# Hybrid block of recurrent, attention, state-space and routed layers

A Trainium2 kernel in raw Bass, and a series of changes to it. Each change is traced through the code, then its result is given.

The kernel keeps the activations in `X`, with `G` = 4 groups of `C` = 32 channels on the 128 partitions, and takes them through a sequence of layers. PE, ScalarE and VectorE each run their own instruction stream, and named semaphores in `s` order the hand-overs, while a `Chain` orders steps within one engine. The two recurrences take 256 steps: `bank_fill` places inputs in a PSUM bank, a step matmul adds the state term, and ScalarE writes the next state. `norm_tensor`, `norm_scalar` and `norm_vector` share the channel normalisation, with 1/sigma formed as `Exp` of -0.5 times `Ln`. Attention, gated state-space and routed layers follow, with PSUM banks reused under semaphore waits.

## The inputs

The reference program's inputs, by name, type and shape:

~~~text
x: float32 [16, 32, 16, 16]
L0_conv_A: float32 [16, 16]
L0_conv_Bm: float32 [16, 64]
L0_conv_Cm: float32 [64, 16]
L0_conv_D: float32 [64]
L0_conv_W_in: float32 [64, 32]
L0_conv_b_in: float32 [64]
L0_conv_W_out: float32 [32, 64]
L0_conv_b_out: float32 [32]
L0_conv_gamma: float32 [32]
L0_conv_beta: float32 [32]
L1_conv_w1: float32 [16, 32]
L1_conv_b1: float32 [16]
L1_conv_a1: float32 []
L1_conv_w2: float32 [16, 32]
L1_conv_b2: float32 [16]
L1_conv_a2: float32 []
L1_conv_wa: float32 [32, 32]
L1_conv_ba: float32 [32]
L1_conv_aa: float32 []
L2_attn_wq: float32 [32, 32]
L2_attn_wk: float32 [32, 32]
L2_attn_wv: float32 [32, 32]
L2_attn_wo: float32 [32, 32]
L2_attn_lora_A_q: float32 [8, 32]
L2_attn_lora_B_q: float32 [32, 8]
L2_attn_lora_A_k: float32 [8, 32]
L2_attn_lora_B_k: float32 [32, 8]
L2_attn_lora_A_v: float32 [8, 32]
L2_attn_lora_B_v: float32 [32, 8]
L2_ffn_W: float32 [32, 32]
L2_ffn_V: float32 [32, 32]
L2_ffn_gamma: float32 [32]
L2_ffn_beta: float32 [32]
L3_attn_fwd_in_proj: float32 [32, 164]
L3_attn_fwd_conv_w: float32 [96, 4]
L3_attn_fwd_conv_b: float32 [96]
L3_attn_fwd_A_log: float32 [4]
L3_attn_fwd_dt_bias: float32 [4]
L3_attn_fwd_D: float32 [4]
L3_attn_fwd_norm_w: float32 [64]
L3_attn_fwd_out_proj: float32 [64, 32]
L3_attn_bwd_in_proj: float32 [32, 164]
L3_attn_bwd_conv_w: float32 [96, 4]
L3_attn_bwd_conv_b: float32 [96]
L3_attn_bwd_A_log: float32 [4]
L3_attn_bwd_dt_bias: float32 [4]
L3_attn_bwd_D: float32 [4]
L3_attn_bwd_norm_w: float32 [64]
L3_attn_bwd_out_proj: float32 [64, 32]
L3_ffn_ffn_w1: float32 [33, 19, 32, 128]
L3_ffn_ffn_b1: float32 [33, 19, 128]
L3_ffn_ffn_w2: float32 [33, 19, 128, 32]
L3_ffn_ffn_b2: float32 [33, 19, 32]
L3_ffn_wq: float32 [33, 19, 32, 32]
L3_ffn_wk: float32 [33, 19, 32, 32]
L3_ffn_wv: float32 [33, 19, 32, 32]
L3_ffn_wo: float32 [33, 19, 32, 32]
L3_ffn_attn_mask: bool [33, 19]
L3_ffn_ffn_mask: bool [33, 19]
~~~

## The kernel

This version passes the check below. Parts that the changes do not touch are left out, as marked.

~~~python
from contextlib import ExitStack
import numpy as np
import concourse.bass as bass
from concourse import mybir
ALU = mybir.AluOpType
ACT = mybir.ActivationFunctionType
F32 = mybir.dt.float32
BF16 = mybir.dt.bfloat16
U32 = mybir.dt.uint32
I32 = mybir.dt.int32
AX = mybir.AxisListType.X
P = 128
B, C, T = 16, 32, 256
G = P // C
J = B // G
N = J * T
HALF = N // 2
TT = T // P
HEADS = 4
HD = C // HEADS
E2 = 2 * C
NS = 16
PH = E2 // HEADS
K = 4
NB, NOPS, HID = 33, 19, 128
ARENA = 29696
STATES = B * (T + 1)
BANKS = 8
STEP_BANK = HALF // B
assert BANKS * STEP_BANK == T
UNITS = 3 * B
STEPS = (4, 3, 3)
assert np.prod(STEPS) >= NB
EPS = 1e-5
MASKED = -1e30
ROWS = 2 * G * HEADS
EXP_LN = "natural_log_exp_and_others"
WEIGHTS = [
    ("ident", P), ("centre", P), ("avg_by_group", G), ("block", P), ("eps", 1), ("one", 1),
    ("L0_W_in", P), ("L0_BmT", P), ("L0_AT", P), ("L0_Cm", P), ("L0_W_outT", P),
    ("L0_D", 1), ("L0_b_in", 1), ("L0_W_inT", E2), ("L0_beta", 1), ("L0_gamma", 1), ("L0_b_out", 1),
    ("L1_w1T", P), ("L1_w2T", P), ("L1_waT", P),
    ("L1_b1", 1), ("L1_b2", 1), ("L1_ba", 1), ("L1_a1", 1), ("L1_a2", 1), ("L1_aa", 1),
# ... lines 44 to 51 left out
for _d in ("fwd", "bwd"):
    WEIGHTS += [(f"{_d}_proj", E2 + 2 * NS), (f"{_d}_taps", E2 + 2 * NS), (f"{_d}_z", 2 * P), (f"{_d}_bx", 1),
                (f"{_d}_bB", 1), (f"{_d}_bC", 1), (f"{_d}_D", 1), (f"{_d}_norm", 1), (f"{_d}_out", 2 * C)]
COL = {}
NW = 0
# ... lines 57 to 59 left out
CONSTS = [("identb", P), ("zeros", P), ("mask_above", P), ("mask_below", P), ("zeros2", P)]
CCOL = {}
NC = 0
# ... lines 63 to 65 left out
def hybrid_block(nc, x, weights, consts, w1, b1, w2, b2, wq, wk, wv, wo, attn_mask, ffn_mask, out):
    with ExitStack() as ctx:
        def sb(name, shape, dt=F32):
            return ctx.enter_context(nc.sbuf_tensor(name, shape, dt))
        class Signals(dict):
            def __missing__(self, what):
                self[what] = ctx.enter_context(nc.semaphore("s_" + what.replace(" ", "_")))
                return self[what]
        s = Signals()
        class Chain:
            def __init__(self, eng, sem):
                self.eng, self.sem, self.n = eng, sem, 0
            def __call__(self, ins):
                self.n += 1
                ins.then_inc(self.sem, 1)
                self.eng.wait_ge(self.sem, self.n)
        ps = ctx.enter_context(nc.psum_tensor("ps", [P, 8, HALF], F32))
        wsb = sb("wsb", [P, NW])
        csb = sb("csb", [P, NC], BF16)
        def W(name, rows=P):
            at, w = COL[name]
            return wsb[0:rows, at:at + w]
        def CB(name, rows=P):
            at, w = CCOL[name]
            return csb[0:rows, at:at + w]
        def CB_pair(first, second):
            assert CCOL[first][0] + CCOL[first][1] == CCOL[second][0]
            return csb[:, CCOL[first][0]:CCOL[second][0] + CCOL[second][1]]
        def banks(a, b):
            return ps[:, a:b, :].rearrange("p a b -> p (a b)")
        X = sb("X", [P, N])
# ... lines 97 to 119 left out
            def __init__(self):
                self.at = 0
            def __call__(self, *dims):
                n = int(np.prod(dims))
                v = arena[:, self.at:self.at + n]
                self.at += n
                assert self.at <= ARENA - STATES
                names = " ".join("abcd"[:len(dims)])
                if len(dims) == 1:
                    return v
                return v.rearrange(f"p ({names}) -> p {names}", **dict(zip("abcd", dims)))
# ... lines 131 to 171 left out
        Xj = X[:].rearrange("p (j t) -> p j t", j=J)
        def halves(t):
            return [t[:, h * HALF:(h + 1) * HALF] for h in range(2)]
        def norm_tensor(pe, n):
            for h in range(2):
                pe.wait_ge(s["X ready"], n + 1)
                nc.tensor.matmul(ps[:, h, :], W("centre"), halves(X)[h], start=True, stop=True).then_inc(s["centred"], 1)
            for h in range(2):
                pe.wait_ge(s["squares"], 2 * n + h + 1)
                nc.tensor.matmul(ps[:, 6 + h, :], W("block"), halves(sq)[h], start=True, stop=True).then_inc(s["variance"], 1)
        def norm_vector(dve, n):
            for h in range(2):
                dve.wait_ge(s["1/sigma"], 2 * n + h + 1)
                nc.vector.tensor_tensor(halves(xn)[h], halves(sq)[h], ps[:, h, :], ALU.mult).then_inc(s["normalised"], 1)
        def norm_scalar(act, n):
            act.preload_act_table_set(EXP_LN)
            for h in range(2):
                act.wait_ge(s["centred"], 2 * n + h + 1)
                nc.scalar.activation(halves(sq)[h], ps[:, h, :], ACT.Square, scale=C ** -0.5).then_inc(s["squares"], 1)
            for h in range(2):
                act.wait_ge(s["variance"], 2 * n + h + 1)
                nc.scalar.activation(halves(sq)[h], ps[:, 6 + h, :], ACT.Ln, bias=W("eps")).then_inc(s["log variance"], 1)
                act.wait_ge(s["log variance"], 2 * n + h + 1)
                nc.scalar.activation(halves(sq)[h], halves(sq)[h], ACT.Exp, scale=-0.5).then_inc(s["1/sigma"], 1)
        xnj = xn[:].rearrange("p (j t) -> p j t", j=J)
        def fills(n, k, g):
            return G * (BANKS * n + k) + g
        def bank_fill(pe, n, k, g, rows, w_in):
            group = slice(C * g, C * (g + 1))
            if g > 0:
                pe.wait_ge(s["bank filled"], fills(n, k, g))
            nc.tensor.matmul(ps[0:rows, k, g * P:(g + 1) * P], w_in[group, C * g:C * g + rows],
                             xnj[group, :, STEP_BANK * k:STEP_BANK * (k + 1)], start=(g == 0), stop=True, skip_group_check=True)\
                .then_inc(s["bank filled"], 1)
        def bank_out(k, g, rows, w_out):
            mm = nc.tensor.matmul(ps[C * g:C * g + C, k, 0:P], w_out, states[0:rows, g, :, STEP_BANK * k + 1:STEP_BANK * (k + 1) + 1],
                                  start=True, stop=True)
            if g == G - 1:
                mm.then_inc(s["bank out"], 1)
        def step_columns(k, rows, t):
            return ps[0:rows, k, :].rearrange("p (b t) -> p b t", t=STEP_BANK)[:, :, t]
        def recur_tensor(pe, n, rows, w_in, w_state, w_out):
            for t in range(T):
                k, r = t // STEP_BANK, t % STEP_BANK
                if r == 0 and n == 0:
                    pe.wait_ge(s["bank biased"], k + 1)
                if r == 0 and n == 1:
                    pe.wait_ge(s["bank filled"], fills(n, k, G))
                if t > 0:
                    pe.wait_ge(s["state"], n * T + t)
                nc.tensor.matmul(step_columns(k, rows, r), w_state, states[0:rows, :, :, t].rearrange("p g j -> p (g j)"),
                                 start=False, stop=True, skip_group_check=True).then_inc(s["pre-state"], 1)
                if k > 0 and r in (4, 7, 10, 13):
                    bank_out(k - 1, (r - 4) // 3, rows, w_out)
                if k < BANKS - 1 and r in (17, 20, 23, 26):
                    if n == 0 and k + 1 == 6 and r == 17:
                        pe.wait_ge(s["L0 skip added"], 2)
                    if n == 1 and STEP_BANK * (k + 1) == P and r == 17:
                        pe.wait_ge(s["F input"], 2)
                    bank_fill(pe, n, k + 1, (r - 17) // 3, rows, w_in)
            pe.wait_ge(s["state"], (n + 1) * T)
            for g in range(G):
                bank_out(BANKS - 1, g, rows, w_out)
        def recur_scalar(act, n, rows, func):
            for t in range(T):
                act.wait_ge(s["pre-state"], n * T + t + 1)
                nc.scalar.activation(states[0:rows, :, :, t + 1].rearrange("p g j -> p (g j)"),
                                     step_columns(t // STEP_BANK, rows, t % STEP_BANK), func).then_inc(s["state"], 1)
        def add_bank_out(dve, n, k):
            dve.wait_ge(s["bank out"], BANKS * n + k + 1)
            cols = Xj[:, :, STEP_BANK * k:STEP_BANK * (k + 1)]
            return nc.vector.tensor_tensor(cols, cols, ps[:, k, 0:P].rearrange("p (j t) -> p j t", j=J), ALU.add)
        def gate(dve, link, d, j):
            dve.wait_ge(s["M products"], 3 * B * d + 12 * (j + 1))
            link(nc.vector.scalar_tensor_tensor(yg[:, j, :], xf[:, j, :], W(("fwd", "bwd")[d] + "_D"), ps[:, 6 + j % 2, :],
                                                ALU.mult, ALU.add))
            dve.wait_ge(s["M z"], 4 * (d + 1))
            nc.vector.tensor_tensor(yg[:, j, :], yg[:, j, :], zf[:, j, :], ALU.mult).then_inc(s["M y"], 1)
        def decay_part(link, d, part):
            rows, dst = cs[ROWS * d:ROWS * (d + 1), :, :], c3[ROWS * part:ROWS * (part + 1), :, :]
            link(nc.vector.tensor_copy(dst, rows))
            if part < 2:
                link(nc.vector.tensor_tensor(rows, rows, dst, ALU.subtract))
        def decay_operand(d, k):
            sums = c3[:, :, 1 - d:1 - d + T]
            if k < G:
                return nc.vector.tensor_scalar(key_side[d][k // 2][:, k % 2, :].rearrange("p (j t) -> p j t", j=J), sums,
                                               W("key_rows")[:, k:k + 1], W("query_ones")[:, k:k + 1], ALU.mult, ALU.add)
            h = k - G
            return nc.vector.tensor_scalar(query_side[d][:, h, :].rearrange("p (j t) -> p j t", j=J), sums,
                                           W("query_rows")[:, h:h + 1], W("key_minus_ones")[:, h:h + 1], ALU.mult, ALU.add)
# ... lines 263 to 314 left out
        M_BLOCKS = (((0, 0), (0, 1), (1, 1)), ((0, 0), (1, 0), (1, 1)))
# ... lines 316 to 332 left out
            def attention(i, op, n):
                for m, w in enumerate((wq, wk, wv, wo)):
                    sp.dma_start(w4[:, m, :], w[bass.ds(i, 1), bass.ds(op, 1), :, :].rearrange("a b c d -> (a b) c d")
                                 .to_broadcast([G, C, C])).then_inc(s["R attention weights"], 16)
            def feed_forward(i, op, n, step):
                at = (bass.ds(i, 1), bass.ds(op, 1))
                sp.dma_start(w1s, w1[at[0], at[1], :, :].rearrange("a b c d -> (a b) c d").to_broadcast([G, C, HID]))\
                    .then_inc(s["R first weights"], 16)
                sp.wait_ge(s["R ffn written"], n * 2)
                sp.dma_start(b1s, b1[at[0], at[1], :].rearrange("a b (c d) -> (a b c) d", d=1)).then_inc(s["R ffn weights"], 16)
                sp.dma_start(w2s, w2[at[0], at[1], :, :].rearrange("a b c d -> (a b c) d")).then_inc(s["R ffn weights"], 16)
                sp.dma_start(b2s, b2[at[0], at[1], :].rearrange("a b (c d) -> (a b) c d", d=1).to_broadcast([G, C, 1]))\
                    .then_inc(s["R ffn weights"], 16)
# ... lines 346 to 350 left out
        def _(pe):
# ... lines 352 to 354 left out
            nc.tensor.matmul(ps[0:E2, 5, 0:1], W("L0_W_inT", C), W("L0_beta", C), start=True, stop=True).then_inc(s["L0 folds"], 1)
            pe.wait_ge(s["L0 z bias"], 1)
            nc.tensor.matmul(ps[:, 4, 2 * P:3 * P], W("L0_W_in", E2), d_wout[:], start=True, stop=True)
            nc.tensor.matmul(ps[:, 5, 2:3], W("L0_BmT", E2), z_b[:], start=True, stop=True)
            nc.tensor.matmul(ps[:, 5, 1:2], d_wout[:], z_b[:], start=True, stop=True).then_inc(s["L0 folds"], 1)
            norm_tensor(pe, 0)
            pe.wait_ge(s["L0 weights"], 1)
            pe.wait_ge(s["normalised"], 2)
            for g in range(G):
                bank_fill(pe, 0, 0, g, NS, u_w[:])
            for h in range(2):
                nc.tensor.matmul(ps[:, 6 + h, :], g2[:], halves(xn)[h], start=True, stop=True).then_inc(s["L0 skip"], 1)
            recur_tensor(pe, 0, NS, u_w[:], W("L0_AT", NS)[:, 0:NS], g1[0:NS, 0:C])
            pe.wait_ge(s["weights loaded"], 16)
            for i, w in enumerate("qkv"):
                mm = nc.tensor.matmul(ps[:, 0, i * P:(i + 1) * P], W("L2_A_" + w, HD), W(f"L2_B_{w}T", HD), start=True, stop=True)
            mm.then_inc(s["lora products"], 1)
            pe.wait_ge(s["gn done"], 1)
            for i, w in enumerate(("L1_w2T", "L1_w1T", "L1_waT")):
                for h in range(2):
                    nc.tensor.matmul(ps[:, 2 * i + h, :], W(w), halves(xn)[h], start=True, stop=True).then_inc(s["L1 proj"], 1)
            queries = pm[:, 1, :].rearrange("p (j t) -> p j t", j=J)
            pe.wait_ge(s["L1 prelu"], 2)
# ... lines 378 to 431 left out
            for u in range(UNITS + 5):
                if u < UNITS:
                    b, part = u // 3, u % 3
                    j, g = b // G, b % G
                    if b < G and part == 0:
                        pe.wait_ge(s["L2 keys"] if g % 2 else s["L2 keys scalar"], g // 2 + 1)
                    if u >= 3:
                        pe.wait_ge(s["L2 exp"], u - 2)
# ... lines 440 to 462 left out
                if u >= 5 and (u - 5) % 3 == 0 and (u - 5) // 3 < B:
# ... lines 464 to 468 left out
                    for qt, kt in ((0, 0), (1, 0), (1, 1)):
                        for h in range(HEADS):
                            part, c0 = (0, h * P) if qt == 0 else (1 + h // 2, (h % 2) * T + kt * P)
                            mm = nc.tensor.matmul(ps[C * h:C * h + C, 6 + b % 2, qt * P:(qt + 1) * P],
                                                  vt[:, j * TT + kt, C * g:C * g + C], prob6[:, (3 * b + part) % 6, c0:c0 + P],
                                                  start=(kt == 0), stop=(kt == qt))
                    mm.then_inc(s["L2 pv"], 1)
                if u >= 7 and (u - 7) % 3 == 0:
                    b = (u - 7) // 3
                    pe.wait_ge(s["L2 attended"], b + 1)
                    nc.tensor.matmul(ps[C * (b % G):C * (b % G) + C, 6 + b % 2, T:2 * T], W("L2_wo_by_head"),
                                     oat[:, (b % G) * T:(b % G + 1) * T], start=True, stop=True).then_inc(s["L2 out"], 1)
            norm_tensor(pe, 2)
            pe.wait_ge(s["normalised"], 6)
            for h in range(2):
                nc.tensor.matmul(ps[:, 4 + h, :], W("F_WT"), halves(xn)[h], start=True, stop=True).then_inc(s["F proj"], 1)
            pe.wait_ge(s["F row stats"], 1)
            nc.tensor.matmul(ps[:, 6, 0:2], W("avg_g"), fst[:, 0:2], start=True, stop=True).then_inc(s["F stats"], 1)
            pe.wait_ge(s["F input"], 1)
            for g in range(G):
                bank_fill(pe, 1, 0, g, C, W("ident"))
            recur_tensor(pe, 1, C, W("ident"), W("F_VT", C)[:, 0:C], W("ident", C)[:, 0:C])
            norm_tensor(pe, 3)
            pe.wait_ge(s["normalised"], 8)
            for h in range(2):
                mm = nc.tensor.matmul(ps[0:2 * ROWS, 4 + h, :], W("M_dtW"), halves(xn)[h], start=True, stop=True)
            mm.then_inc(s["M dt proj"], 1)
            def project_x(d):
                off = (K - 1) * d
                for gp in range(2):
                    for h in range(2):
                        for gl in range(2):
                            mm = nc.tensor.matmul(ps[E2 * gl:E2 * (gl + 1), 2 * gp + h, :], wx[:, d, :],
                                                  xs[:, 2 * h:2 * h + 2, 2 * gp + gl, off:off + T], start=True, stop=True)
                        mm.then_inc(s["M x proj"], 1)
            def project_z(d):
                for gp in range(2):
                    for h in range(2):
                        nc.tensor.matmul(ps[:, 2 * gp + h, :], W(("fwd", "bwd")[d] + "_z")[:, gp * P:(gp + 1) * P], halves(xn)[h],
                                         start=True, stop=True).then_inc(s["M z proj"], 1)
            def project_out(d):
                pe.wait_ge(s["M squares"], J * (d + 1))
                for bank, lhs, rhs, done in ((4, W("avg_e"), zf, s["M mean squares"]), (6, wout[:, d, :], yg, s["M out"])):
                    for h in range(2):
                        for gp in range(2):
                            mm = nc.tensor.matmul(ps[2 * C * gp:2 * C * (gp + 1), bank + h, :], lhs,
                                                  rhs[:, 2 * h:2 * h + 2, gp * T:(gp + 1) * T], start=True, stop=True)
                        mm.then_inc(done, 1)
# ... lines 517 to 526 left out
            for d in range(2):
# ... lines 528 to 540 left out
                for i in range(2):
                    if d == 1:
                        pe.wait_ge(s["M mean squares saved"] if i == 0 else s["M out saved"], 2 if i == 0 else 1)
                    elif i == 1:
                        pe.wait_ge(s["M dt by token"], 1)
# ... lines 546 to 661 left out
            def feed_forward(i, op, n, step):
                for k in range(2 * G):
                    if k >= 4:
                        done = s["R relu scalar"] if k % 2 == 0 else s["R relu vector"]
                        pe.wait_ge(done, n * 4 + (k - 4) // 2 + 1)
                    if k < G:
                        pe.wait_ge(s["R first weights spread"], n * G + (k + 1))
                    nc.tensor.matmul(ps[:, k % 4, :], w1z[:, k % G, :], halves(xn)[k // G], start=True, stop=True)\
                        .then_inc(s["R hidden"], 1)
                    if k in (5, 7):
                        h = (k - 5) // 2
                        pe.wait_ge(s["R ffn weights"], n * 48 + 48)
                        for name in ("R relu scalar", "R relu vector"):
                            pe.wait_ge(s[name], n * 4 + (2 * h + 2))
                        for g in range(G):
                            nc.tensor.matmul(ps[C * g:C * g + C, 4 + h, :], w2s, hidden[:, G * h + g, :], start=True, stop=True)\
                                .then_inc(s["R ffn out"], 1)
            routed("tensor", pe, attention, feed_forward)
        @block.scalar
        def _(act):
            norm_scalar(act, 0)
            act.preload_act_table(ACT.Tanh)
            recur_scalar(act, 0, NS, ACT.Tanh)
            act.preload_act_table_set(EXP_LN)
            act.wait_ge(s["gn stats"], 1)
            nc.scalar.activation(rstd[:], mv[:, :, 1], ACT.Ln, bias=W("eps")).then_inc(s["gn log"], 1)
            act.wait_ge(s["gn log"], 1)
            nc.scalar.activation(rstd[:], rstd[:], ACT.Exp, scale=-0.5).then_inc(s["gn sigma"], 1)
            for i, bias in enumerate(("L1_b2", "L1_b1", "L1_ba")):
                act.wait_ge(s["L1 proj"], 2 * i + 2)
                nc.scalar.activation(pr[:, i, :], ps[:, 2 * i:2 * i + 2, :].rearrange("p a b -> p (a b)"), ACT.Identity,
                                     bias=W(bias)).then_inc(s["L1 biased"], 1)
            for b in range(B + 2):
                if b < B:
                    act.wait_ge(s["L1 minus max"], b + 1)
                    if b >= 3:
                        act.wait_ge(s["L1 turned"], b - 2)
                    for qt in range(TT):
                        ins = nc.scalar.activation(by_query1[:, b % 3, qt * T:(qt + 1) * T], ps[:, b % 3, qt * T:(qt + 1) * T], ACT.Exp,
                                                   bias=softmax1[:, b % 3, 1, qt:qt + 1], accum_out=softmax1[:, b % 3, 2, qt:qt + 1])
                    ins.then_inc(s["L1 exp"], 1)
                if b == 1:
# ... lines 704 to 713 left out
            def keys_scalar(g):
                for h in range(HEADS):
                    gh = g * HEADS + h
                    ins = nc.scalar.activation(kz[:, gh, :, :].rearrange("p j t -> p (j t)"), qk[:, 1, :], ACT.Copy,
                                               scale=W("head_mask")[:, gh:gh + 1])
                ins.then_inc(s["L2 keys scalar"], 1)
            keys_scalar(0)
            act.wait_ge(s["L2 proj"], 5)
            nc.scalar.activation(vt[:].rearrange("p a b -> p (a b)"), banks(0, 2), ACT.Copy).then_inc(s["L2 values by token"], 1)
            for u in range(UNITS + 2):
                if u == 1:
                    keys_scalar(2)
                if u < UNITS:
                    heads, width = (HEADS, P) if u % 3 == 0 else (2, T)
                    act.wait_ge(s["L2 minus max"], u + 1)
                    if u >= 3:
                        act.wait_ge(s["L2 turned"], u - 2)
                    for h in range(heads):
                        ins = nc.scalar.activation(by_query[:, u % 3, h * width:(h + 1) * width],
                                                   ps[:, u % 3, h * width:(h + 1) * width], ACT.Exp,
                                                   bias=softmax[:, u % 3, 1, h:h + 1], scale=HD ** -0.5,
                                                   accum_out=softmax[:, u % 3, 2, h:h + 1])
                    ins.then_inc(s["L2 exp"], 1)
                if u >= 2:
                    v = u - 2
                    act.wait_ge(s["L2 turned"], v + 1)
                    if v >= 6:
                        act.wait_ge(s["L2 pv"], v // 3 - 1)
                    nc.scalar.activation(prob6[:, v % 6, :], ps[:, 3 + v % 3, :], ACT.Copy).then_inc(s["L2 turned saved"], 1)
            norm_scalar(act, 2)
            act.wait_ge(s["F variance"], 1)
            nc.scalar.activation(fst[:, 3:4], fst[:, 3:4], ACT.Ln, bias=W("eps")).then_inc(s["F log"], 1)
            act.wait_ge(s["F log"], 1)
            nc.scalar.activation(fst[:, 3:4], fst[:, 3:4], ACT.Exp, scale=-0.5).then_inc(s["F sigma"], 1)
            act.preload_act_table(ACT.Sigmoid)
            recur_scalar(act, 1, C, ACT.Sigmoid)
            norm_scalar(act, 3)
            rows = 2 * ROWS
            act.wait_ge(s["M dt steps"], 1)
            nc.scalar.activation(drow[0:rows, 1, :], drow[0:rows, 1, :], ACT.Exp).then_inc(s["M dt exp"], 1)
            nc.scalar.activation(fst[0:rows, 4:5], W("M_A_log", rows), ACT.Exp).then_inc(s["M dt exp"], 1)
            act.wait_ge(s["M dt exp"], 1)
            nc.scalar.activation(drow[0:rows, 1, :], drow[0:rows, 1, :], ACT.Ln, bias=W("one", rows)).then_inc(s["M dt log"], 1)
            act.preload_act_table(ACT.Silu)
            def gates(d):
                for k in range(4):
                    gp, h = k // 2, k % 2
                    act.wait_ge(s["M z proj"], 4 * d + k + 1)
                    nc.scalar.activation(zf[:, 2 * h:2 * h + 2, gp * T:(gp + 1) * T],
                                         ps[:, k, :].rearrange("p (j t) -> p j t", j=2), ACT.Silu).then_inc(s["M z"], 1)
            def sigmas(d):
                for h in range(2):
                    act.wait_ge(s["M mean squares"], 2 * d + h + 1)
                    nc.scalar.activation(halves(oat)[h], halves(oat)[h] if d == 0 else ps[:, 4 + h, :], ACT.Ln, bias=W("eps"))\
                        .then_inc(s["M log"], 1)
                    act.wait_ge(s["M log"], 2 * d + h + 1)
                    nc.scalar.activation(halves(oat)[h], halves(oat)[h], ACT.Exp, scale=-0.5).then_inc(s["M sigma"], 1)
            def squares(d, j):
                act.wait_ge(s["M y"], J * d + j + 1)
                nc.scalar.activation(zf[:, j, :], yg[:, j, :], ACT.Square).then_inc(s["M squares"], 1)
            gates(0)
            for d in range(2):
                name = ("fwd", "bwd")[d]
                if d == 1:
                    act.wait_ge(s["M y"], J)
                for k in range(4):
                    gp, h = k // 2, k % 2
                    act.wait_ge(s["M x proj"], 4 * d + k + 1)
                    nc.scalar.activation(xf[:, 2 * h:2 * h + 2, gp * T:(gp + 1) * T],
                                         ps[:, k, :].rearrange("p (j t) -> p j t", j=2), ACT.Silu, bias=W(name + "_bx"))\
                        .then_inc(s["M x"], 1)
                if d == 0:
                    act.wait_ge(s["M dt turned"], 1)
                    nc.scalar.activation(dtt.rearrange("p a b -> p (a b)"), ps[:, 6, :], ACT.Copy).then_inc(s["M dt by token"], 1)
                if d == 1:
                    for h in range(2):
                        act.wait_ge(s["M mean squares"], h + 1)
                        nc.scalar.activation(halves(oat)[h], ps[:, 4 + h, :], ACT.Copy).then_inc(s["M mean squares saved"], 1)
                act.wait_ge(s["M bc"], 2 * d + 1)
                nc.scalar.activation(bp, banks(4, 6), ACT.Silu, bias=W(name + "_bB")).then_inc(s["M B"], 1)
                act.wait_ge(s["M bc"], 2 * d + 2)
                nc.scalar.activation(cp, banks(6, 8), ACT.Silu, bias=W(name + "_bC")).then_inc(s["M C"], 1)
                if d == 1:
                    gates(1)
                act.preload_act_table_set(EXP_LN)
                for n in range(3 * B):
                    count = 3 * B * d + n
                    act.wait_ge(s["M exponent"], count + 1)
                    if count >= 3:
                        act.wait_ge(s["M gram"], count - 2)
                    nc.scalar.activation(decay[:, n % 3, :], ps[:, n % 4, :], ACT.Exp).then_inc(s["M decay"], 1)
                    if n % 12 == 6 and n > 12:
                        squares(d, n // 12 - 1)
                    if d == 1 and n == 2:
                        act.wait_ge(s["M mean squares saved"], 2)
                        sigmas(0)
                squares(d, J - 1)
                if d == 0:
                    act.preload_act_table(ACT.Silu)
            act.wait_ge(s["M forward added"], 1)
            sigmas(1)
            norm_scalar(act, 4)
            def attention(i, op, n):
                for m, dst in enumerate((rq[:, 0, :], rq[:, 1, :], oat[:])):
                    act.wait_ge(s["R proj"], n * 3 + (m + 1))
                    nc.scalar.activation(dst, banks(2 * m, 2 * m + 2), ACT.Copy).then_inc(s["R copied"], 1)
                act.wait_ge(s["R values turned"], n + 1)
                nc.scalar.activation(vt[:].rearrange("p a b -> p (a b)"), banks(6, 8), ACT.Copy).then_inc(s["R values by token"], 1)
                for b in range(B):
                    act.wait_ge(s["R scores T"], n * B + (b + 1))
                    if b >= 2:
                        act.wait_ge(s["R pv"], n * B + (b - 1))
                    nc.scalar.activation(prob[:, b % 2, 0:HALF], ps[:, b % 4, :], ACT.Exp, scale=C ** -0.5).then_inc(s["R exp"], 1)
            def feed_forward(i, op, n, step):
                act.wait_ge(s["R ffn weights"], n * 48 + 48)
                for k in range(0, 2 * G, 2):
                    act.wait_ge(s["R hidden"], n * 8 + (k + 1))
                    nc.scalar.activation(hidden[:, k, :], ps[:, k % 4, :], ACT.Relu, bias=b1s).then_inc(s["R relu scalar"], 1)
            routed("scalar", act, attention, feed_forward)
        @block.vector
        def _(dve):
# ... lines 835 to 841 left out
            dve.wait_ge(s["L0 d_wout"], 2)
            nc.vector.scalar_tensor_tensor(u_w[:], ps[:, 4, 0:P], W("L0_gamma"), W("block"), ALU.mult, ALU.mult)
            nc.vector.tensor_tensor(g1[:], W("block"), ps[:, 4, P:2 * P], ALU.mult).then_inc(s["L0 z bias"], 1)
            dve.wait_ge(s["L0 folds"], 2)
            nc.vector.scalar_tensor_tensor(g2[:], ps[:, 4, 2 * P:3 * P], W("L0_gamma"), W("block"), ALU.mult, ALU.mult)
            nc.vector.tensor_copy(u_b[:], ps[:, 5, 2:3])
            nc.vector.tensor_tensor(o_b[:], W("L0_b_out"), ps[:, 5, 1:2], ALU.add).then_inc(s["L0 weights"], 1)
            norm_vector(dve, 0)
            def bias_bank(k):
                dve.wait_ge(s["bank filled"], fills(0, k, G))
                nc.vector.tensor_scalar(ps[0:NS, k, :], ps[0:NS, k, :], u_b[0:NS], None, ALU.add).then_inc(s["bank biased"], 1)
            bias_bank(0)
            for h in range(2):
                dve.wait_ge(s["L0 skip"], h + 1)
                nc.vector.scalar_tensor_tensor(halves(X)[h], ps[:, 6 + h, :], o_b[:], halves(X)[h], ALU.add, ALU.add)\
                    .then_inc(s["L0 skip added"], 1)
            dve.wait_ge(s["L0 skip added"], 2)
# ... lines 859 to 867 left out
            link(nc.vector.tensor_copy(acting[:], flags.rearrange("p n o -> p (n o)")))
            for k in range(BANKS):
                if k > 0:
                    add_bank_out(dve, 0, k - 1)
                if 0 < k < BANKS - 1:
                    bias_bank(k + 1)
            link(add_bank_out(dve, 0, BANKS - 1))
            for j in range(J):
                ins = nc.vector.bn_stats(bn6[:, j, :], Xj[:, j, :])
            link(ins)
            for j in range(J):
                ins = nc.vector.bn_aggr(mv[:, j, :], bn6[:, j, :])
            ins.then_inc(s["gn stats"], 1)
            dve.wait_ge(s["lora products"], 1)
            link(nc.vector.tensor_copy(lora[:].rearrange("p a b -> p (a b)"), ps[:, 0, 0:3 * P]))
            dve.wait_ge(s["gn sigma"], 1)
            for j in range(J):
                ins = nc.vector.tensor_scalar(xn[:, j * T:(j + 1) * T], Xj[:, j, :], mv[:, j, 0:1], rstd[:, j:j + 1],
                                              ALU.subtract, ALU.mult)
            ins.then_inc(s["gn done"], 1)
            for i, w in enumerate("qkv"):
                link(nc.vector.scalar_tensor_tensor(wqkv[:, i, :], lora[:, i, :], 2.0,
                                                    W("block"), ALU.mult, ALU.mult))
                link(nc.vector.tensor_tensor(wqkv[:, i, :], wqkv[:, i, :], W(f"L2_w{w}T"), ALU.add))
# ... lines 892 to 897 left out
            def prelu(i, slope):
                dve.wait_ge(s["L1 biased"], i + 1)
                link(nc.vector.tensor_scalar(pm[:, i, :], pr[:, i, :], 0.0, W(slope), ALU.min, ALU.mult))
                nc.vector.scalar_tensor_tensor(pm[:, i, :], pr[:, i, :], 0.0, pm[:, i, :], ALU.max, ALU.add)\
                    .then_inc(s["L1 prelu"], 1)
# ... lines 903 to 939 left out
            def keys_vector(g):
                for h in range(HEADS):
                    gh = g * HEADS + h
                    ins = nc.vector.tensor_scalar(kz[:, gh, :, :].rearrange("p j t -> p (j t)"), qk[:, 1, :],
                                                  W("head_mask")[:, gh:gh + 1], None, ALU.mult)
                ins.then_inc(s["L2 keys"], 1)
            for u in range(UNITS + 6):
# ... lines 947 to 966 left out
                if u >= 6 and (u - 6) % 3 == 0 and (u - 6) // 3 < B:
                    b = (u - 6) // 3
                    dve.wait_ge(s["L2 pv"], b + 1)
                    if b >= G:
                        dve.wait_ge(s["L2 out"], b - G + 1)
                    nc.vector.tensor_copy(oat[:, (b % G) * T:(b % G + 1) * T], ps[:, 6 + b % 2, 0:T]).then_inc(s["L2 attended"], 1)
                if u >= 8 and (u - 8) % 3 == 0:
                    b = (u - 8) // 3
                    dve.wait_ge(s["L2 out"], b + 1)
                    rows = X[C * (b % G):C * (b % G) + C, (b // G) * T:(b // G + 1) * T]
                    ins = nc.vector.tensor_tensor(rows, rows, ps[C * (b % G):C * (b % G) + C, 6 + b % 2, T:2 * T], ALU.add)
                    ins.then_inc(s["L2 added"] if b < B - 1 else s["X ready"], 1)
            norm_vector(dve, 2)
            for h in range(2):
# ... lines 981 to 988 left out
            link(nc.vector.tensor_tensor(fst[:, 4:5], fst[:, 2:3], fst[:, 2:3], ALU.mult))
            nc.vector.tensor_tensor(fst[:, 3:4], fst[:, 3:4], fst[:, 4:5], ALU.subtract).then_inc(s["F variance"], 1)
            dve.wait_ge(s["F sigma"], 1)
            link(nc.vector.tensor_tensor(fst[:, 5:6], fst[:, 3:4], W("F_gamma"), ALU.mult))
            link(nc.vector.tensor_tensor(fst[:, 6:7], fst[:, 2:3], fst[:, 5:6], ALU.mult))
# ... lines 994 to 1018 left out
            nc.vector.scalar_tensor_tensor(drow[0:rows, 1, :], drow[0:rows, 0, :], -1.0, drow[0:rows, 0, :], ALU.mult, ALU.min)\
                .then_inc(s["M dt steps"], 1)
            dve.wait_ge(s["M dt log"], 1)
            nc.vector.scalar_tensor_tensor(drow[0:rows, 3, :], drow[0:rows, 0, :], 0.0, drow[0:rows, 1, :], ALU.max, ALU.add)\
                .then_inc(s["M dt"], 1)
# ... lines 1024 to 1038 left out
            for d, name in enumerate(("fwd", "bwd")):
# ... lines 1040 to 1043 left out
                def times_dt(q):
                    dve.wait_ge(s["M x turned"], 4 * d + q + 1)
                    for i in range(2):
                        ins = nc.vector.tensor_tensor(
                            xdt[:, 2 * q:2 * q + 2].rearrange("p a g (q i) e -> p a (g q) (i e)", i=2)
                            [:, :, :, i * (C + PH):i * (C + PH) + PH],
                            ps[:, q, :].rearrange("p (a r e) -> p a r e", a=2, e=2 * PH)[:, :, :, i * PH:(i + 1) * PH],
                            dtt[:, 2 * q:2 * q + 2, :].rearrange("p a (r i) -> p a r i", i=2)
                            [:, :, d * ROWS // 2:d * ROWS // 2 + 2 * G, i:i + 1].to_broadcast([P, 2, 2 * G, PH]), ALU.mult)
                    return ins
                def split_b(g):
                    nc.vector.tensor_scalar(bz[:, g, :, :].rearrange("p j t -> p (j t)"), bp, W("group_mask")[:, g:g + 1],
                                            None, ALU.mult).then_inc(s["M B split"], 1)
# ... lines 1057 to 1062 left out
                for n in range(3 * B):
# ... lines 1064 to 1084 left out
                    if d == 1 and n % 12 == 8:
                        dve.wait_ge(s["M sigma"], 2)
                        cols = slice((n // 12) * T, (n // 12 + 1) * T)
                        link(nc.vector.tensor_tensor(projected[:, cols], projected[:, cols], oat[:, cols], ALU.mult))
# ... lines 1089 to 1092 left out
            for h in range(2):
                dve.wait_ge(s["M sigma"], 2 + h + 1)
                dve.wait_ge(s["M out"], 2 + h + 1)
                link(nc.vector.tensor_tensor(halves(oat)[h], halves(oat)[h], ps[:, 6 + h, :], ALU.mult))
# ... lines 1097 to 1101 left out
            def pick(n):
                nc.vector.transpose(h0[:], xn[0:C, 0:C]).then_inc(picks, 1)
                dve.wait_ge(picks, n * 3 + 1)
                dve.sem_inc(s["vector pick step"], 1)
                nc.vector.max(best[:], h0[0:1, 0:NOPS]).then_inc(picks, 1)
                dve.wait_ge(picks, n * 3 + 2)
                dve.sem_inc(s["vector pick step"], 1)
                nc.vector.max_index(op_at[:], best[:], h0[0:1, 0:NOPS]).then_inc(picks, 1)
                dve.wait_ge(picks, n * 3 + 3)
                nc.vector.memset(h0[0:1, 0:1], 0.0).then_inc(s["op picked"], 1)
            def attention(i, op, n):
# ... lines 1113 to 1133 left out
                for h in range(2):
                    dve.wait_ge(s["R pv"], n * B + B // 2 * (h + 1))
                    cols = slice(h * HALF, (h + 1) * HALF)
                    nc.vector.reciprocal(den[:, cols], banks(6, 8)[:, cols]).then_inc(s["R reciprocal"], 1)
                    dve.wait_ge(s["R reciprocal"], n * 2 + (h + 1))
                    ins = nc.vector.tensor_tensor(oat[:, cols], den[:, cols], banks(4, 6)[:, cols], ALU.mult)
                ins.then_inc(s["R attended"], 1)
# ... lines 1141 to 1143 left out
            def feed_forward(i, op, n, step):
                dve.wait_ge(s["R first weights"], n * 16 + 16)
                for g in range(G):
                    nc.vector.tensor_scalar(w1z[:, g, :], w1s, W("group_mask")[:, g:g + 1], None, ALU.mult)\
                        .then_inc(s["R first weights spread"], 1)
                dve.wait_ge(s["R ffn weights"], n * 48 + 48)
                def out_half(h):
                    dve.wait_ge(s["R ffn out"], n * 8 + 4 * (h + 1))
                    nc.vector.tensor_scalar(halves(xn)[h], ps[:, 4 + h, :], b2s, None, ALU.add).then_inc(s["R ffn written"], 1)
                for k in range(1, 2 * G, 2):
                    if k == 2 * G - 1:
                        out_half(0)
                        dve.wait_ge(s["R ffn written"], n * 2 + 1)
                        pick(step)
                    dve.wait_ge(s["R hidden"], n * 8 + (k + 1))
                    nc.vector.tensor_scalar(hidden[:, k, :], ps[:, k % 4, :], b1s, 0.0, ALU.add, ALU.max)\
                        .then_inc(s["R relu vector"], 1)
                out_half(1)
                dve.wait_ge(s["R ffn written"], n * 2 + 2)
# ... lines 1163 to 1165 left out
def _grouped(w):
    out = np.zeros((P, P), np.float32)
    for g in range(G):
        out[C * g:C * g + w.shape[0], C * g:C * g + w.shape[1]] = w
    return out
def _slots(v):
    out = np.zeros(v.shape[:-1] + (G, C), np.float32)
    out[..., :, :v.shape[-1]] = v[..., None, :]
    return out.reshape(v.shape[:-1] + (P,))
def _pack(a):
    w = np.zeros((P, NW), np.float32)
    def put(name, v):
        at, width = COL[name]
        v = np.asarray(v, np.float32)
        if v.ndim == 1:
            v = v[:, None]
        assert v.shape[1] == width, (name, v.shape)
        w[:v.shape[0], at:at + width] = v
# ... lines 1184 to 1189 left out
    put("avg_g", np.tile(np.eye(C), (G, G)) / G)
# ... lines 1191 to 1199 left out
    put("L0_W_in", np.tile(a["L0_conv_W_in"], (1, G)))
# ... lines 1201 to 1203 left out
    put("L0_W_outT", np.tile(a["L0_conv_W_out"].T, (1, G)))
# ... lines 1205 to 1208 left out
    put("L0_gamma", np.tile(a["L0_conv_gamma"], G))
    put("L0_b_out", np.tile(a["L0_conv_b_out"], G))
# ... lines 1211 to 1219 left out
    for n in "qkv":
        put(f"L2_A_{n}", np.tile(a["L2_attn_lora_A_" + n], (1, G)))
        put(f"L2_B_{n}T", np.tile(a["L2_attn_lora_B_" + n].T, (1, G)))
    freq = (1.0 / np.float32(10000.0) ** (np.arange(0, HD, 2, dtype=np.float32) / HD)).astype(np.float32)
    angle = np.arange(T, dtype=np.float32)[:, None] * freq[None, :]
    put("cos", np.tile(np.repeat(np.cos(angle), 2, axis=1).T, (P // HD, 1)))
    put("sin", np.tile(np.repeat(np.sin(angle), 2, axis=1).T, (P // HD, 1)))
    put("F_WT", _grouped(a["L2_ffn_W"].T))
    put("F_VT", _grouped(a["L2_ffn_V"].T))
    put("F_gamma", np.tile(a["L2_ffn_gamma"], G))
    put("F_beta", np.tile(a["L2_ffn_beta"], G))
    dtw, dtb, alog = (np.zeros(n + (2, 2, G, HEADS), np.float32) for n in ((P,), (), ()))
    for d, name in enumerate(("fwd", "bwd")):
        m = {k: a[f"L3_attn_{name}_{k}"] for k in ("in_proj", "conv_w", "conv_b", "A_log", "dt_bias", "D", "norm_w", "out_proj")}
        taps = m["conv_w"].T if d == 0 else m["conv_w"].T[::-1]
        put(name + "_proj", np.tile(m["in_proj"][:, E2:2 * E2 + 2 * NS], (K, 1)))
# ... lines 1236 to 1240 left out
        put(name + "_bx", np.tile(m["conv_b"][:E2], 2))
        put(name + "_bB", _slots(m["conv_b"][E2:E2 + NS]))
        put(name + "_bC", _slots(m["conv_b"][E2 + NS:]))
        put(name + "_D", np.tile(np.repeat(m["D"], PH), 2))
        put(name + "_norm", np.tile(m["norm_w"], 2))
# ... lines 1246 to 1257 left out
    for name, v in (("key_rows", of_group * use[:, None]), ("query_ones", of_group * (1 - use[:, None])),
                    ("query_rows", of_head * (1 - use[:, None])), ("key_minus_ones", -1 * of_head * use[:, None])):
        put(name, np.tile(v, (3, 1)))
    put("avg_e", np.repeat(np.repeat(np.eye(2), E2, axis=0), C, axis=1) / E2)
    return w
def _pack_consts(dtype):
    c = np.zeros((P, NC), np.float32)
    def put(name, v):
        at, width = CCOL[name]
        c[:v.shape[0], at:at + width] = v
    r = np.arange(P)
    put("identb", np.eye(P))
    put("mask_above", np.where(r[None, :] > r[:, None], MASKED, 0))
    put("mask_below", np.where(r[None, :] < r[:, None], MASKED, 0))
    return c.astype(dtype)
def _words(mask):
    padded = np.zeros(mask.shape + (4,), np.uint8)
    padded[..., 0] = mask.view(np.uint8)
    return padded.view(np.int32)[..., 0]
def kernel(**inputs):
# ... lines 1278 to 1290 left out
    args = {k: nc.dram_tensor(k, v.shape, mybir.dt.from_np(v.dtype), kind="ExternalInput").ap() for k, v in arrays.items()}
    args["out"] = nc.dram_tensor("out", (B, C, 16, 16), F32, kind="ExternalOutput").ap()
# ... lines 1293 to 1295 left out
~~~

## The check

Each version is built for the chip and then run in the instruction-level simulator with its race detector on. The run must end, and the outputs must be finite and agree with the reference within bounds. A version can fail by a data race (a PSUM bank conflict among them), a semaphore race, a deadlock, NaN or inf, wrong values, a read of memory that it has not written, or a refusal by the build. The simulator fills memory that was never written with NaN and refuses most reads of bytes that still belong to an earlier tile.

## Change 1, to the kernel above

~~~diff
--- before.py
+++ after.py
@@ -184,7 +184,8 @@
                 dve.wait_ge(s["1/sigma"], 2 * n + h + 1)
                 nc.vector.tensor_tensor(halves(xn)[h], halves(sq)[h], ps[:, h, :], ALU.mult).then_inc(s["normalised"], 1)
         def norm_scalar(act, n):
-            act.preload_act_table_set(EXP_LN)
+            if n in (0, 3):
+                act.preload_act_table_set(EXP_LN)
             for h in range(2):
                 act.wait_ge(s["centred"], 2 * n + h + 1)
                 nc.scalar.activation(halves(sq)[h], ps[:, h, :], ACT.Square, scale=C ** -0.5).then_inc(s["squares"], 1)
@@ -848,7 +849,7 @@
             nc.vector.tensor_tensor(o_b[:], W("L0_b_out"), ps[:, 5, 1:2], ALU.add).then_inc(s["L0 weights"], 1)
             norm_vector(dve, 0)
             def bias_bank(k):
-                dve.wait_ge(s["bank filled"], fills(0, k, G))
+                dve.wait_ge(s["bank filled"], k + 1)
                 nc.vector.tensor_scalar(ps[0:NS, k, :], ps[0:NS, k, :], u_b[0:NS], None, ALU.add).then_inc(s["bank biased"], 1)
             bias_bank(0)
             for h in range(2):
@@ -879,8 +880,9 @@
                 ins = nc.vector.bn_aggr(mv[:, j, :], bn6[:, j, :])
             ins.then_inc(s["gn stats"], 1)
             dve.wait_ge(s["lora products"], 1)
-            link(nc.vector.tensor_copy(lora[:].rearrange("p a b -> p (a b)"), ps[:, 0, 0:3 * P]))
+            nc.vector.tensor_copy(lora[:].rearrange("p a b -> p (a b)"), ps[:, 0, 0:3 * P])
             dve.wait_ge(s["gn sigma"], 1)
+            link(nc.vector.reciprocal(rstd[:], rstd[:]))
             for j in range(J):
                 ins = nc.vector.tensor_scalar(xn[:, j * T:(j + 1) * T], Xj[:, j, :], mv[:, j, 0:1], rstd[:, j:j + 1],
                                               ALU.subtract, ALU.mult)
~~~

The change loads `EXP_LN` in `norm_scalar` only for n of 0 and 3, has `bias_bank` wait for `k + 1` on "bank filled", unlinks the copy into `lora` and adds a `reciprocal` of `rstd`. Two things are to be checked: whether that count means all `G` fills of bank `k` have landed, and whether `rstd` holds 1/sigma when `tensor_scalar` multiplies by it.

`G` is `P // C` = 4. PE issues four fills for bank 0, and every `bank_fill` ends in `.then_inc(s["bank filled"], 1)`, so bank `k` is complete at `fills(0, k, G)` = 4k + 4, which is 4 for bank 0. `bias_bank(0)` now waits for `k + 1` = 1, the count after the fill with g = 0. The same count releases the fill with g = 1, which waits for `fills(0, 0, 1)` = 1. VectorE then rewrites `ps[0:NS, k, :]`, 512 columns on partitions 0 to 15, while PE writes columns 128 to 255 there. No wait orders the two. The Trainium skill, "PSUM — Partial Sum Buffer", says that two engines on one bank and quadrant collide, even on different bytes.

`rstd` leaves ScalarE as exp(-0.5 ln(var + eps)), already 1/sigma. The linked `reciprocal` makes it sigma, and `tensor_scalar` multiplies by that. This second fault lies after the 256-step recurrence; the bank race stands before its first step and is met first.

Verdict: it fails with a data race.

Result: the version failed with a data race.

~~~text
PsumBankConflict: PSUM bank conflict (core 0): PE WRITE(ps) and the earlier DVE WRITE(ps) both use PSUM bank 0, partitions 0-31, and nothing orders them: the earlier instruction is DVE instruction #11 and engine PE is only synchronized with DVE instructions through #10. Two engines may not access one 2048-byte PSUM bank within the same 32-partition quadrant at the same time, reads included and whether or not their bytes overlap (here partitions 0-15 on DVE and 0-15 on PE): the bank is one single-ported RAM per partition and the hardware does not arbitrate. On trn2 the NEFF runs to completion and NRT reports TRAINIUM_NC_ERROR_TYPE_PSUM_COLLISION (NRT_EXEC_COMPLETED_WITH_ERR, code 1004), a colliding read can return corrupted data and a colliding Activation or DVE write is mostly dropped; measured for every pairing of a PE write, an Activation read or write and a DVE read or write in one block, clean across quadrants and across banks. Order the two with a semaphore wait, or put them on different banks. (neuron-cc's scheduler fences such pairs, in a pass concourse does not run; Tile serializes the accesses to each PSUM bank.)
[cut]
~~~

## Change 2, to the kernel above

~~~diff
--- before.py
+++ after.py
@@ -184,7 +184,8 @@
                 dve.wait_ge(s["1/sigma"], 2 * n + h + 1)
                 nc.vector.tensor_tensor(halves(xn)[h], halves(sq)[h], ps[:, h, :], ALU.mult).then_inc(s["normalised"], 1)
         def norm_scalar(act, n):
-            act.preload_act_table_set(EXP_LN)
+            if n in (0, 3):
+                act.preload_act_table_set(EXP_LN)
             for h in range(2):
                 act.wait_ge(s["centred"], 2 * n + h + 1)
                 nc.scalar.activation(halves(sq)[h], ps[:, h, :], ACT.Square, scale=C ** -0.5).then_inc(s["squares"], 1)
@@ -682,15 +683,13 @@
             norm_scalar(act, 0)
             act.preload_act_table(ACT.Tanh)
             recur_scalar(act, 0, NS, ACT.Tanh)
-            act.preload_act_table_set(EXP_LN)
             act.wait_ge(s["gn stats"], 1)
-            nc.scalar.activation(rstd[:], mv[:, :, 1], ACT.Ln, bias=W("eps")).then_inc(s["gn log"], 1)
-            act.wait_ge(s["gn log"], 1)
-            nc.scalar.activation(rstd[:], rstd[:], ACT.Exp, scale=-0.5).then_inc(s["gn sigma"], 1)
+            nc.scalar.activation(rstd[:], mv[:, :, 1], ACT.Sqrt, bias=W("eps")).then_inc(s["gn sigma"], 1)
             for i, bias in enumerate(("L1_b2", "L1_b1", "L1_ba")):
                 act.wait_ge(s["L1 proj"], 2 * i + 2)
                 nc.scalar.activation(pr[:, i, :], ps[:, 2 * i:2 * i + 2, :].rearrange("p a b -> p (a b)"), ACT.Identity,
                                      bias=W(bias)).then_inc(s["L1 biased"], 1)
+            act.preload_act_table(ACT.Exp)
             for b in range(B + 2):
                 if b < B:
                     act.wait_ge(s["L1 minus max"], b + 1)
@@ -720,6 +719,7 @@
             keys_scalar(0)
             act.wait_ge(s["L2 proj"], 5)
             nc.scalar.activation(vt[:].rearrange("p a b -> p (a b)"), banks(0, 2), ACT.Copy).then_inc(s["L2 values by token"], 1)
+            act.preload_act_table(ACT.Exp)
             for u in range(UNITS + 2):
                 if u == 1:
                     keys_scalar(2)
~~~

The change computes `rstd` with one `Sqrt` in place of `Ln` and `Exp`, limits the `EXP_LN` load in `norm_scalar` to n of 0 and 3, and moves or adds table preloads. Two things are to be checked: whether `rstd` holds 1/sigma when `tensor_scalar` multiplies `Xj` by it, and whether every activation after a moved or dropped preload finds its function in the active table set.

`mv[:, :, 1]` holds the variance that `bn_aggr` wrote. The new `ACT.Sqrt` line writes sqrt(var + eps) into `rstd` and raises "gn sigma" to 1. VectorE passes `dve.wait_ge(s["gn sigma"], 1)`, and its next statement is the loop of `J` = 4 `tensor_scalar` calls, which subtract `mv[:, j, 0:1]` and multiply by `rstd[:, j:j + 1]`. The diff alters no vector line. The version it starts from stored exp(-0.5 ln(var + eps)), so that multiply expects 1/sigma. It now receives sigma, and `xn` is off by the factor var + eps.

`Sqrt` now follows the `Tanh` preload, and `norm_scalar(act, 2)` runs `Ln` without a preload of its own. The Trainium skill, "ScalarE: Activation LUTs", says that a compiler pass puts a table load before each activation that needs one. The preloads therefore move the cost of loads and leave the functions intact.

The fault is the missing inversion: the three `L1` projections multiply a wrongly scaled `xn`, and the output values are wrong.

Verdict: it gives wrong values.

Result: the version gave wrong values.

~~~text
output 0 (16, 32, 16, 16): relative error 3.563e-01 (under 2e-2 is asked for); farthest at (15, 2, 6, 5): -1.2255456447601318 for 6.560415744781494
~~~

## Change 3, to the kernel above

~~~diff
--- before.py
+++ after.py
@@ -34,7 +34,6 @@
 EPS = 1e-5
 MASKED = -1e30
 ROWS = 2 * G * HEADS
-EXP_LN = "natural_log_exp_and_others"
 WEIGHTS = [
     ("ident", P), ("centre", P), ("avg_by_group", G), ("block", P), ("eps", 1), ("one", 1),
     ("L0_W_in", P), ("L0_BmT", P), ("L0_AT", P), ("L0_Cm", P), ("L0_W_outT", P),
@@ -184,7 +183,7 @@
                 dve.wait_ge(s["1/sigma"], 2 * n + h + 1)
                 nc.vector.tensor_tensor(halves(xn)[h], halves(sq)[h], ps[:, h, :], ALU.mult).then_inc(s["normalised"], 1)
         def norm_scalar(act, n):
-            act.preload_act_table_set(EXP_LN)
+            act.preload_act_table(ACT.Ln)
             for h in range(2):
                 act.wait_ge(s["centred"], 2 * n + h + 1)
                 nc.scalar.activation(halves(sq)[h], ps[:, h, :], ACT.Square, scale=C ** -0.5).then_inc(s["squares"], 1)
@@ -194,15 +193,11 @@
                 act.wait_ge(s["log variance"], 2 * n + h + 1)
                 nc.scalar.activation(halves(sq)[h], halves(sq)[h], ACT.Exp, scale=-0.5).then_inc(s["1/sigma"], 1)
         xnj = xn[:].rearrange("p (j t) -> p j t", j=J)
-        def fills(n, k, g):
-            return G * (BANKS * n + k) + g
-        def bank_fill(pe, n, k, g, rows, w_in):
-            group = slice(C * g, C * (g + 1))
-            if g > 0:
-                pe.wait_ge(s["bank filled"], fills(n, k, g))
-            nc.tensor.matmul(ps[0:rows, k, g * P:(g + 1) * P], w_in[group, C * g:C * g + rows],
-                             xnj[group, :, STEP_BANK * k:STEP_BANK * (k + 1)], start=(g == 0), stop=True, skip_group_check=True)\
-                .then_inc(s["bank filled"], 1)
+        def bank_fill(n, k, g, rows, w_in):
+            mm = nc.tensor.matmul(ps[0:rows, k, g * P:(g + 1) * P], w_in[:, C * g:C * g + rows],
+                                  xnj[:, :, STEP_BANK * k:STEP_BANK * (k + 1)], start=(g == 0), stop=True, skip_group_check=True)
+            if g == G - 1:
+                mm.then_inc(s["bank filled"], 1)
         def bank_out(k, g, rows, w_out):
             mm = nc.tensor.matmul(ps[C * g:C * g + C, k, 0:P], w_out, states[0:rows, g, :, STEP_BANK * k + 1:STEP_BANK * (k + 1) + 1],
                                   start=True, stop=True)
@@ -215,8 +210,6 @@
                 k, r = t // STEP_BANK, t % STEP_BANK
                 if r == 0 and n == 0:
                     pe.wait_ge(s["bank biased"], k + 1)
-                if r == 0 and n == 1:
-                    pe.wait_ge(s["bank filled"], fills(n, k, G))
                 if t > 0:
                     pe.wait_ge(s["state"], n * T + t)
                 nc.tensor.matmul(step_columns(k, rows, r), w_state, states[0:rows, :, :, t].rearrange("p g j -> p (g j)"),
@@ -228,7 +221,7 @@
                         pe.wait_ge(s["L0 skip added"], 2)
                     if n == 1 and STEP_BANK * (k + 1) == P and r == 17:
                         pe.wait_ge(s["F input"], 2)
-                    bank_fill(pe, n, k + 1, (r - 17) // 3, rows, w_in)
+                    bank_fill(n, k + 1, (r - 17) // 3, rows, w_in)
             pe.wait_ge(s["state"], (n + 1) * T)
             for g in range(G):
                 bank_out(BANKS - 1, g, rows, w_out)
@@ -361,7 +354,7 @@
             pe.wait_ge(s["L0 weights"], 1)
             pe.wait_ge(s["normalised"], 2)
             for g in range(G):
-                bank_fill(pe, 0, 0, g, NS, u_w[:])
+                bank_fill(0, 0, g, NS, u_w[:])
             for h in range(2):
                 nc.tensor.matmul(ps[:, 6 + h, :], g2[:], halves(xn)[h], start=True, stop=True).then_inc(s["L0 skip"], 1)
             recur_tensor(pe, 0, NS, u_w[:], W("L0_AT", NS)[:, 0:NS], g1[0:NS, 0:C])
@@ -486,7 +479,7 @@
             nc.tensor.matmul(ps[:, 6, 0:2], W("avg_g"), fst[:, 0:2], start=True, stop=True).then_inc(s["F stats"], 1)
             pe.wait_ge(s["F input"], 1)
             for g in range(G):
-                bank_fill(pe, 1, 0, g, C, W("ident"))
+                bank_fill(1, 0, g, C, W("ident"))
             recur_tensor(pe, 1, C, W("ident"), W("F_VT", C)[:, 0:C], W("ident", C)[:, 0:C])
             norm_tensor(pe, 3)
             pe.wait_ge(s["normalised"], 8)
@@ -682,7 +675,7 @@
             norm_scalar(act, 0)
             act.preload_act_table(ACT.Tanh)
             recur_scalar(act, 0, NS, ACT.Tanh)
-            act.preload_act_table_set(EXP_LN)
+            act.preload_act_table(ACT.Ln)
             act.wait_ge(s["gn stats"], 1)
             nc.scalar.activation(rstd[:], mv[:, :, 1], ACT.Ln, bias=W("eps")).then_inc(s["gn log"], 1)
             act.wait_ge(s["gn log"], 1)
@@ -795,7 +788,7 @@
                 nc.scalar.activation(cp, banks(6, 8), ACT.Silu, bias=W(name + "_bC")).then_inc(s["M C"], 1)
                 if d == 1:
                     gates(1)
-                act.preload_act_table_set(EXP_LN)
+                act.preload_act_table(ACT.Ln)
                 for n in range(3 * B):
                     count = 3 * B * d + n
                     act.wait_ge(s["M exponent"], count + 1)
@@ -825,6 +818,7 @@
                         act.wait_ge(s["R pv"], n * B + (b - 1))
                     nc.scalar.activation(prob[:, b % 2, 0:HALF], ps[:, b % 4, :], ACT.Exp, scale=C ** -0.5).then_inc(s["R exp"], 1)
             def feed_forward(i, op, n, step):
+                act.preload_act_table(ACT.Relu)
                 act.wait_ge(s["R ffn weights"], n * 48 + 48)
                 for k in range(0, 2 * G, 2):
                     act.wait_ge(s["R hidden"], n * 8 + (k + 1))
@@ -848,7 +842,7 @@
             nc.vector.tensor_tensor(o_b[:], W("L0_b_out"), ps[:, 5, 1:2], ALU.add).then_inc(s["L0 weights"], 1)
             norm_vector(dve, 0)
             def bias_bank(k):
-                dve.wait_ge(s["bank filled"], fills(0, k, G))
+                dve.wait_ge(s["bank filled"], k + 1)
                 nc.vector.tensor_scalar(ps[0:NS, k, :], ps[0:NS, k, :], u_b[0:NS], None, ALU.add).then_inc(s["bank biased"], 1)
             bias_bank(0)
             for h in range(2):
@@ -879,7 +873,7 @@
                 ins = nc.vector.bn_aggr(mv[:, j, :], bn6[:, j, :])
             ins.then_inc(s["gn stats"], 1)
             dve.wait_ge(s["lora products"], 1)
-            link(nc.vector.tensor_copy(lora[:].rearrange("p a b -> p (a b)"), ps[:, 0, 0:3 * P]))
+            nc.vector.tensor_copy(lora[:].rearrange("p a b -> p (a b)"), ps[:, 0, 0:3 * P])
             dve.wait_ge(s["gn sigma"], 1)
             for j in range(J):
                 ins = nc.vector.tensor_scalar(xn[:, j * T:(j + 1) * T], Xj[:, j, :], mv[:, j, 0:1], rstd[:, j:j + 1],
~~~

The change makes `bank_fill` contract over all partitions and signal once per bank, drops its waits, preloads tables by function and unlinks the copy into `lora`. Two things are to be checked: whether each bank's fills give the same sums and have landed before `bias_bank` or a step matmul uses them, and whether `lora` is completely written before `scalar_tensor_tensor` reads it.

`u_w` is built with a multiply by `W("block")`, so its columns for group g are zero on the rows of other groups, and `W("ident")` has its ones on the diagonal. Contracting all 128 partitions therefore adds zeros to the same sums. The fill with g = `G - 1` signals, and matmuls complete in program order, so `k + 1` means that all four fills of bank `k` have landed. The step matmuls follow the fills on PE itself. This place holds.

The copy into `lora` now raises no semaphore. VectorE next waits for "gn sigma", which ScalarE raises after "gn stats"; that chain reaches back to the last `bn_aggr`, issued before the copy. Four `tensor_scalar` calls follow, then `scalar_tensor_tensor` reads `lora[:, i, :]` with no further wait, so the read is unordered against the write.

The Trainium skill, "VectorE: DVE Perf Modes", measured such stale reads gone with one intervening operation, and four stand here. By that measurement the read would not be stale, but the race detector requires a wait or an explicit drain between the two.

Verdict: it fails with a data race.

Result: the version failed with a data race.

~~~text
RaceCondition: Single-core race (core 0)
READ(lora) without proper synchronization with prior op WRITE(lora) which is DVE instruction #107, but this READ is only synchronized with DVE instructions through #106.
Prior Instruction I-6465 : DVE TensorCopy wait:S[s_lora_products]>=1 out=[dt.float32@lora_set:[[384, 128], [1, 384]]] in=[dt.float32@ps_set:[[4096, 128], [1, 384]]] 
Current Instruction I-6471 : DVE TensorScalarPtr out=[dt.float32@wqkv_set:[[384, 128], [1, 128]]] in=[dt.float32@lora_set:[[384, 128], [1, 128]], 2, dt.float32@wsb_set+260:[[4932, 128], [1, 128]]] op0=AluOpType.mult reverse0=False op1=AluOpType.mult reverse1=False apply_transpose=False is_tensor_scalar_addr=False is_scalar_tensor_tensor=True is_tensor_tensor_scan=False negate_second_output=False  update:S[s_vector_step]++1
~~~

## Change 4, to the kernel above

~~~diff
--- before.py
+++ after.py
@@ -184,7 +184,8 @@
                 dve.wait_ge(s["1/sigma"], 2 * n + h + 1)
                 nc.vector.tensor_tensor(halves(xn)[h], halves(sq)[h], ps[:, h, :], ALU.mult).then_inc(s["normalised"], 1)
         def norm_scalar(act, n):
-            act.preload_act_table_set(EXP_LN)
+            if n in (0, 3):
+                act.preload_act_table_set(EXP_LN)
             for h in range(2):
                 act.wait_ge(s["centred"], 2 * n + h + 1)
                 nc.scalar.activation(halves(sq)[h], ps[:, h, :], ACT.Square, scale=C ** -0.5).then_inc(s["squares"], 1)
@@ -720,6 +721,7 @@
             keys_scalar(0)
             act.wait_ge(s["L2 proj"], 5)
             nc.scalar.activation(vt[:].rearrange("p a b -> p (a b)"), banks(0, 2), ACT.Copy).then_inc(s["L2 values by token"], 1)
+            act.preload_act_table(ACT.Exp)
             for u in range(UNITS + 2):
                 if u == 1:
                     keys_scalar(2)
@@ -742,9 +744,7 @@
                     nc.scalar.activation(prob6[:, v % 6, :], ps[:, 3 + v % 3, :], ACT.Copy).then_inc(s["L2 turned saved"], 1)
             norm_scalar(act, 2)
             act.wait_ge(s["F variance"], 1)
-            nc.scalar.activation(fst[:, 3:4], fst[:, 3:4], ACT.Ln, bias=W("eps")).then_inc(s["F log"], 1)
-            act.wait_ge(s["F log"], 1)
-            nc.scalar.activation(fst[:, 3:4], fst[:, 3:4], ACT.Exp, scale=-0.5).then_inc(s["F sigma"], 1)
+            nc.scalar.activation(fst[:, 3:4], fst[:, 3:4], ACT.Sqrt, bias=W("eps")).then_inc(s["F sigma"], 1)
             act.preload_act_table(ACT.Sigmoid)
             recur_scalar(act, 1, C, ACT.Sigmoid)
             norm_scalar(act, 3)
~~~

The change computes `fst[:, 3:4]` with one `Sqrt` in place of `Ln` and `Exp`, limits the `EXP_LN` load in `norm_scalar` to n of 0 and 3, and preloads `Exp` before the attention loop. Two things are to be checked: whether `fst[:, 3:4]` holds 1/sigma when it multiplies `F_gamma`, and whether `Ln`, `Exp` and `Sqrt` each run with a table set that holds them.

VectorE subtracts the squared mean `fst[:, 4:5]` from `fst[:, 3:4]` and raises "F variance", so ScalarE receives a variance. The new line applies `ACT.Sqrt` with `bias=W("eps")` in place, storing sqrt(var + eps), which is sigma, and raises "F sigma" to 1. VectorE passes `dve.wait_ge(s["F sigma"], 1)` and at once multiplies `fst[:, 3:4]` by `W("F_gamma")` into `fst[:, 5:6]`. The next line multiplies `fst[:, 2:3]` by that product into `fst[:, 6:7]`. Both lines expect 1/sigma, which exp(-0.5 ln(var + eps)) supplied in the version it starts from. They now carry gamma·sigma, wrong by the factor var + eps in the scale and in the mean term alike.

The attention loop uses `Exp` and `Copy`; `norm_scalar(act, 2)` uses `Ln` and `Exp`, and then comes `Sqrt`. A compiler pass inserts a table load before any activation whose set is not active, so a preload settles when the load is paid and each function is evaluated correctly.

Order and tables hold; the normalisation multiplies where it must divide, and the values come out wrong.

Verdict: it gives wrong values.

Result: the version gave wrong values.

~~~text
output 0 (16, 32, 16, 16): relative error 3.901e-02 (under 2e-2 is asked for); farthest at (12, 10, 10, 13): 0.9960678219795227 for 2.024394989013672
~~~

## Change 5, to the kernel above

~~~diff
--- before.py
+++ after.py
@@ -184,7 +184,8 @@
                 dve.wait_ge(s["1/sigma"], 2 * n + h + 1)
                 nc.vector.tensor_tensor(halves(xn)[h], halves(sq)[h], ps[:, h, :], ALU.mult).then_inc(s["normalised"], 1)
         def norm_scalar(act, n):
-            act.preload_act_table_set(EXP_LN)
+            if n in (0, 3):
+                act.preload_act_table_set(EXP_LN)
             for h in range(2):
                 act.wait_ge(s["centred"], 2 * n + h + 1)
                 nc.scalar.activation(halves(sq)[h], ps[:, h, :], ACT.Square, scale=C ** -0.5).then_inc(s["squares"], 1)
@@ -742,9 +743,7 @@
                     nc.scalar.activation(prob6[:, v % 6, :], ps[:, 3 + v % 3, :], ACT.Copy).then_inc(s["L2 turned saved"], 1)
             norm_scalar(act, 2)
             act.wait_ge(s["F variance"], 1)
-            nc.scalar.activation(fst[:, 3:4], fst[:, 3:4], ACT.Ln, bias=W("eps")).then_inc(s["F log"], 1)
-            act.wait_ge(s["F log"], 1)
-            nc.scalar.activation(fst[:, 3:4], fst[:, 3:4], ACT.Exp, scale=-0.5).then_inc(s["F sigma"], 1)
+            nc.scalar.activation(fst[:, 3:4], fst[:, 3:4], ACT.Sqrt, bias=W("eps")).then_inc(s["F sigma"], 1)
             act.preload_act_table(ACT.Sigmoid)
             recur_scalar(act, 1, C, ACT.Sigmoid)
             norm_scalar(act, 3)
@@ -764,10 +763,8 @@
             def sigmas(d):
                 for h in range(2):
                     act.wait_ge(s["M mean squares"], 2 * d + h + 1)
-                    nc.scalar.activation(halves(oat)[h], halves(oat)[h] if d == 0 else ps[:, 4 + h, :], ACT.Ln, bias=W("eps"))\
-                        .then_inc(s["M log"], 1)
-                    act.wait_ge(s["M log"], 2 * d + h + 1)
-                    nc.scalar.activation(halves(oat)[h], halves(oat)[h], ACT.Exp, scale=-0.5).then_inc(s["M sigma"], 1)
+                    nc.scalar.activation(halves(oat)[h], halves(oat)[h] if d == 0 else ps[:, 4 + h, :], ACT.Sqrt, bias=W("eps"))\
+                        .then_inc(s["M sigma"], 1)
             def squares(d, j):
                 act.wait_ge(s["M y"], J * d + j + 1)
                 nc.scalar.activation(zf[:, j, :], yg[:, j, :], ACT.Square).then_inc(s["M squares"], 1)
~~~

The change computes `fst[:, 3:4]` and the `oat` halves in `sigmas` with one `Sqrt` each in place of `Ln` and `Exp`, and limits the `EXP_LN` load in `norm_scalar` to n of 0 and 3. Two things are to be checked: whether `fst[:, 3:4]` holds 1/sigma when it multiplies `F_gamma`, and whether `oat` holds 1/sigma when it multiplies `projected` and the output banks.

`fst[:, 3:4]` reaches ScalarE as a variance, after VectorE subtracts `fst[:, 4:5]` and raises "F variance". `ACT.Sqrt` with `bias=W("eps")` turns it into sigma and raises "F sigma". VectorE waits for 1, then multiplies `fst[:, 3:4]` by `W("F_gamma")` into `fst[:, 5:6]`, and that by `fst[:, 2:3]` into `fst[:, 6:7]`. The version it starts from delivered exp(-0.5 ln(var + eps)) here, so both terms are wrong by the factor var + eps.

`sigmas` is called for d = 0 and d = 1, and each call raises "M sigma" twice, so the vector waits for 2, 3 and 4 pass. `oat` now holds sqrt(mean square + eps). VectorE multiplies `projected[:, cols]` by it for the forward direction and `ps[:, 6 + h, :]` by it for the other. Each product needed the inverse root, so this is a second fault of the same kind.

The `F` scale is formed before the second recurrence and the `M` layers come after it, so the first fault is met first. Both reach the output as wrong values.

Verdict: it gives wrong values.

Result: the version gave wrong values.

~~~text
output 0 (16, 32, 16, 16): relative error 6.125e-01 (under 2e-2 is asked for); farthest at (5, 10, 10, 13): 14.318960189819336 for 3.2297446727752686
~~~
